# A change to a kernel

A Trainium2 kernel in Tile for eight cores. Each change is traced through the code before it is run; then its result is given, and at the end why.

## The inputs

From the reference program:

~~~python
kernel_name = 'mk_adaln_d1_jaxref_r8_272dc4'
~~~

The reference program's inputs, by name, type and shape, before any split over the cores:

~~~text
L0_attn_x: bfloat16 [8, 256, 256]
L0_attn_rms1_w: bfloat16 [256]
L0_attn_rms2_w: bfloat16 [256]
L0_attn_Wq: bfloat16 [256, 1536]
L0_attn_Wk: bfloat16 [256, 1536]
L0_attn_Wv: bfloat16 [256, 3072]
L0_attn_Wa: bfloat16 [256, 32]
L0_attn_Wb: bfloat16 [256, 32]
L0_attn_Wg: bfloat16 [256, 3072]
L0_attn_dt_bias: bfloat16 [32]
L0_attn_A_log: bfloat16 [32]
L0_attn_conv_q_w: bfloat16 [1536, 4]
L0_attn_conv_k_w: bfloat16 [1536, 4]
L0_attn_conv_v_w: bfloat16 [3072, 4]
L0_attn_gnorm_w: bfloat16 [96]
L0_attn_Wo: bfloat16 [3072, 256]
L0_attn_W1: bfloat16 [256, 704]
L0_attn_W3: bfloat16 [256, 704]
L0_attn_W2: bfloat16 [704, 256]
L0_ffn_gate_w: bfloat16 [256, 8]
L0_ffn_w1: bfloat16 [8, 256, 128]
L0_ffn_b1: bfloat16 [8, 128]
L0_ffn_w2: bfloat16 [8, 128, 256]
L0_ffn_b2: bfloat16 [8, 256]
L0_ffn_shared_w1: bfloat16 [256, 256]
L0_ffn_shared_b1: bfloat16 [256]
L0_ffn_shared_w2: bfloat16 [256, 256]
L0_ffn_shared_b2: bfloat16 [256]
L0_c: bfloat16 [8, 256]
L0_wmod: bfloat16 [256, 1536]
~~~

## The kernel

This version passes the check below. Parts that the changes do not touch are left out, as marked.

~~~python
from contextlib import ExitStack
from concourse import bass, mybir
F32 = mybir.dt.float32
BF = mybir.dt.bfloat16
I32 = mybir.dt.int32
AF = mybir.ActivationFunctionType
ALU = mybir.AluOpType
AX = mybir.AxisListType
# ... lines 9 to 15 stand in the diff
LN_EPS = 1e-5
def input_shard_spec():
    return {
        "L0_attn_x": (CORES, None, None),
        "L0_c": (CORES, None),
    }
def kernel(tc, ins, outs):
    nc = tc.nc
    out = outs[0][:, :, :]
    ins = {k: v[tuple(slice(None) for _ in v.shape)] for k, v in ins.items()}
    es = ExitStack()
    with es:
        const = es.enter_context(tc.tile_pool(name="const", bufs=1))
        work = es.enter_context(tc.tile_pool(name="work", bufs=2))
        grp = es.enter_context(tc.tile_pool(name="grp", bufs=1))
        rot = es.enter_context(tc.tile_pool(name="rot", bufs=3))
        psum = es.enter_context(tc.tile_pool(name="psum", bufs=2, space=bass.MemoryType.PSUM))
        _body(tc, nc, ins, out, const, work, grp, rot, psum)
def _body(tc, nc, ins, out, const, work, grp, rot, psum):
    NOSYNC = mybir.DependencyInfo(mybir.DependencyClass.NoSync, mybir.DependencyReason.DATA)
    V, S, G, PE = nc.vector, nc.scalar, nc.gpsimd, nc.tensor
    class Bank:
        def __init__(self, shape, dtype=F32, tag="d", bufs=4):
            self.t = psum.tile(shape, dtype, name="ps_" + tag, tag=tag, bufs=bufs)
            self.last = None
        def mm(self, o, lhsT, rhs, start=True, stop=True):
            i = PE.matmul(o, lhsT=lhsT, rhs=rhs, start=start, stop=stop, skip_group_check=True)
            self._chain(i)
        def tr(self, o, in_, ident):
            self._chain(PE.transpose(o, in_, ident))
        def _chain(self, i):
            if self.last is not None:
                tc.add_manual_dep(i.ins, self.last, NOSYNC, reason="bank order")
            self.last = i.ins.name
    def rsqrt(x, n, tag):
        y = work.tile([128, n], F32, name=tag + "y", tag=f"rsy{n}")
        t = work.tile([128, n], F32, name=tag + "t", tag=f"rst{n}")
        V.tensor_scalar(y[:].bitcast(I32), x.bitcast(I32), -0.5, 1597463007.0, ALU.mult, ALU.add)
        for it in range(3):
            V.tensor_tensor(t[:], x, y[:], ALU.mult)
            V.scalar_tensor_tensor(t[:], t[:], -0.5, y[:], ALU.mult, ALU.mult)
            V.scalar_tensor_tensor(x if it == 2 else y[:], t[:], 1.5, y[:], ALU.add, ALU.mult)
    def bc(ap, shape):
        return ap.to_broadcast(shape)
    xt = const.tile([128, 2, 256], BF, name="xt")
# ... lines 61 to 67 stand in the diff
    wab = const.tile([128, 2, 64], BF, name="wab")
    nc.sync.dma_start(out=wab[:, :, 0:32], in_=ins["L0_attn_Wa"].rearrange("(k p) n -> p k n", p=128))
    nc.sync.dma_start(out=wab[:, :, 32:64], in_=ins["L0_attn_Wb"].rearrange("(k p) n -> p k n", p=128))
    rms1 = const.tile([128, 2], BF, name="rms1")
    nc.sync.dma_start(out=rms1[:], in_=ins["L0_attn_rms1_w"].rearrange("(k p) -> p k", p=128))
    cwqk_in = const.tile([16, 2, 2, 192], BF, name="cwqk_in")
    nc.sync.dma_start(out=cwqk_in[:, 0], in_=ins["L0_attn_conv_k_w"].rearrange("(h r c) k -> h r (c k)", r=2, c=DK))
    nc.sync.dma_start(out=cwqk_in[:, 1], in_=ins["L0_attn_conv_q_w"].rearrange("(h r c) k -> h r (c k)", r=2, c=DK))
# ... lines 76 to 78 left out
    nc.sync.dma_start(out=dtb[:], in_=bc(ins["L0_attn_dt_bias"].unsqueeze(0), [128, 32]))
    alog = const.tile([128, 32], BF, name="alog")
    nc.sync.dma_start(out=alog[:], in_=bc(ins["L0_attn_A_log"].unsqueeze(0), [128, 32]))
# ... lines 82 to 85 left out
    def group_weights(g):
        wqk = grp.tile([128, 2, 2, 4, 2, 64], BF, name="wqk", bufs=2)
        st = grp.tile([128, 2, 2, 384], BF, name="wst", bufs=1)
        nc.sync.dma_start(out=st[:, 0], in_=wk_d[:, :, g * 384:(g + 1) * 384])
        nc.sync.dma_start(out=st[:, 1], in_=wq_d[:, :, g * 384:(g + 1) * 384])
        V.memset(wqk[:, :, :, :, :, 48:64], 0.0)
        for w in range(2):
            for k in range(2):
                V.tensor_copy(out=wqk[:, k, w, :, :, 0:48], in_=st[:, w, k].rearrange("p (h r c) -> p h r c", r=2, c=DK))
        wv = grp.tile([128, 2, 768], BF, name="wv", bufs=2)
        wg = grp.tile([128, 2, 768], BF, name="wg", bufs=2)
        nc.sync.dma_start(out=wv[:], in_=wv_d[:, :, g * 768:(g + 1) * 768])
        nc.sync.dma_start(out=wg[:], in_=wg_d[:, :, g * 768:(g + 1) * 768])
        return wqk, wv, wg
    gw = {0: group_weights(0), 1: group_weights(1)}
    wo = const.tile([128, 24, 256], BF, name="wo")
    wo_d = ins["L0_attn_Wo"].rearrange("(i p) n -> p i n", p=128)
    for i in range(2):
        nc.sync.dma_start(out=wo[:, i * 12:(i + 1) * 12], in_=wo_d[:, i * 12:(i + 1) * 12])
    gnw = const.tile([128, 3], BF, name="gnw")
    gn_d = ins["L0_attn_gnorm_w"].unsqueeze(1)
# ... lines 107 to 112 left out
    ident = const.tile([128, 128], BF, name="ident")
    G.affine_select(out=ident[:], in_=ones[:], pattern=[[1, 128]], compare_op=ALU.is_equal, fill=0.0, base=0, channel_multiplier=-1)
    triu = const.tile([128, 128], BF, name="triu")
    G.affine_select(out=triu[:], in_=ones[:], pattern=[[1, 128]], compare_op=ALU.is_ge, fill=0.0, base=0, channel_multiplier=-1)
    sfx = const.tile([128, 128], BF, name="sfx")
    G.affine_select(out=sfx[:], in_=ones[:], pattern=[[-1, 128]], compare_op=ALU.is_ge, fill=0.0, base=-1, channel_multiplier=1)
    blk1 = const.tile([128, 2], BF, name="blk1")
    V.memset(blk1[:], 0.0)
    V.memset(blk1[0:64, 0:1], 1.0)
    V.memset(blk1[64:128, 1:2], 1.0)
# ... lines 123 to 148 stand in the diff
    dL = [const.tile([128, 128], BF, name=f"dL{c}") for c in range(2)]
    dR = [const.tile([128, 32, 128], BF, name=f"dR{c}", tag=f"dR{c}") for c in range(2)]
    for c in range(2):
        S.copy(out=dR[c][0:96], in_=bc(dsel[:].unsqueeze(2), [96, 32, 128]))
        V.memset(dL[c][96:128], 1.0)
    cps = Bank([128, 2, 4, 16], BF)
    cwqk = const.tile([128, 16, 2, 4], BF, name="cwqk")
    V.memset(cwqk[:], 0.0)
    for w in range(2):
        for r in range(2):
            v = cwqk_in[:, w, r].rearrange("h (c k) -> h c k", k=4)
            for k in range(4):
                cps.tr(cps.t[r * 64:r * 64 + 48, w, k], v[:, :, k], ident[0:16, 0:16])
    for r in range(2):
        V.tensor_copy(out=cwqk[r * 64:r * 64 + 48], in_=cps.t[r * 64:r * 64 + 48].rearrange("p w k h -> p h w k"))
    cps = Bank([128, 4, 24], BF)
    cwv = const.tile([128, 24, 4], BF, name="cwv")
    v = cwv_in[:].rearrange("i (c k) -> i c k", k=4)
    for k in range(4):
        cps.tr(cps.t[:, k], v[:, :, k], ident[0:24, 0:24])
    V.tensor_copy(out=cwv[:], in_=cps.t[:].rearrange("p k i -> p i k"))
    cth = work.tile([128, 2], F32, name="cth")
    S.activation(cth[:], ct[:], AF.Tanh, scale=0.5)
    V.tensor_scalar(cth[:], cth[:], 0.5, 0.5, ALU.mult, ALU.add)
    cs = work.tile([128, 2], F32, name="cs")
    V.tensor_tensor(cs[:], cth[:], ct[:], ALU.mult)
    csb = const.tile([128, 2, 128], BF, name="csb")
    V.tensor_copy(out=csb[:], in_=bc(cs[:].unsqueeze(2), [128, 2, 128]))
    mod = const.tile([128, 6, 256], F32, name="mod")
    def mod_part(i):
        b = Bank([128, 512])
        for k in range(2):
            b.mm(b.t[:], csb[:, k], wmod[:, k, i * 512:(i + 1) * 512], start=k == 0, stop=k == 1)
        V.tensor_copy(out=mod[:, 2 * i:2 * i + 2], in_=b.t[:].rearrange("p (a d) -> p a d", a=2))
    def one_plus(i):
        V.tensor_scalar(mod[:, i], mod[:, i], 1.0, None, ALU.add)
    def clamp(i):
        a = work.tile([128, 256], F32, name="clampa", bufs=1)
        V.scalar_tensor_tensor(a[:], mod[:, i], -1.0, mod[:, i], ALU.mult, ALU.max)
        V.tensor_scalar(a[:], a[:], 0.25, None, ALU.max)
        s = work.tile([128, 256], F32, name="clamps", bufs=1)
        V.tensor_scalar(s[:], mod[:, i], 0.0, 2.0, ALU.is_ge, ALU.mult)
        V.tensor_scalar(s[:], s[:], -1.0, None, ALU.add)
        V.tensor_tensor(mod[:, i], a[:], s[:], ALU.mult)
    mod_part(0)
    one_plus(1)
    def ln_stats(src, tagp):
        st = work.tile([128, 6], F32, name=tagp + "st")
        V.bn_stats(out=st[:], in_=src)
        mv = work.tile([128, 2], F32, name=tagp + "mv")
        V.bn_aggr(out=mv[:], in_=st[:])
        return mv
    def layernorm_mod(dst, src, scale_i, shift_i, tagp):
        mv = ln_stats(src, tagp)
        rs = work.tile([128, 1], F32, name=tagp + "rs")
        V.tensor_scalar(rs[:], mv[:, 1:2], LN_EPS, None, ALU.add)
        rsqrt(rs[:], 1, tagp)
        V.tensor_scalar(dst, src, mv[:, 0:1], rs[:], ALU.subtract, ALU.mult)
        V.tensor_tensor(dst, dst, mod[:, scale_i], ALU.mult)
        V.tensor_tensor(dst, dst, mod[:, shift_i], ALU.add)
    def rms_scale(src, tagp):
        mv = ln_stats(src, tagp)
        ms = work.tile([128, 1], F32, name=tagp + "ms")
        V.tensor_tensor(ms[:], mv[:, 0:1], mv[:, 0:1], ALU.mult)
        V.tensor_tensor(ms[:], ms[:], mv[:, 1:2], ALU.add)
        V.tensor_scalar(ms[:], ms[:], RMS_EPS, None, ALU.add)
        rsqrt(ms[:], 1, tagp)
        return ms
    def transposed(dst, src, wcol):
        for k in range(2):
            b = Bank([128, 256], BF)
            for c in range(2):
                b.tr(b.t[:, c * 128:(c + 1) * 128], src[:, c, k * 128:(k + 1) * 128], ident[:])
            if wcol is None:
                V.tensor_copy(out=dst[:, k], in_=b.t[:])
            else:
                V.tensor_scalar(dst[:, k], b.t[:], wcol[:, k:k + 1], None, ALU.mult)
    h = const.tile([128, 2, 256], F32, name="h", tag="h")
    hr = work.tile([128, 2, 256], BF, name="hr", bufs=1)
    for c in range(2):
        layernorm_mod(h[:, c], xt[:, c], 1, 0, "ln1")
        ms = rms_scale(h[:, c], "r1")
        V.tensor_scalar(hr[:, c], h[:, c], ms[:], None, ALU.mult)
    hT = const.tile([128, 2, 256], BF, name="hT")
    rms1f = const.tile([128, 2], F32, name="rms1f")
    V.tensor_copy(out=rms1f[:], in_=rms1[:])
    rms2f = const.tile([128, 2], F32, name="rms2f")
    V.tensor_copy(out=rms2f[:], in_=rms2[:])
    transposed(hT, hr, rms1f)
    bab = Bank([128, 2, 64])
    for c in range(2):
        for k in range(2):
            bab.mm(bab.t[:, c], hT[:, k, c * 128:(c + 1) * 128], wab[:, k], start=k == 0, stop=k == 1)
    sp = work.tile([128, 2, 32], F32, name="sp")
    V.tensor_tensor(sp[:], bab.t[:, :, 0:32], bc(dtb[:].unsqueeze(1), [128, 2, 32]), ALU.add)
    beta = const.tile([128, 2, 32], F32, name="beta")
    S.activation(beta[:], bab.t[:, :, 32:64], AF.Tanh, scale=0.5)
    V.tensor_scalar(beta[:], beta[:], 0.5, 0.5, ALU.mult, ALU.add)
    S.activation(sp[:], sp[:], AF.Softplus)
    ea = work.tile([128, 32], F32, name="ea")
    S.activation(ea[:], alog[:], AF.Exp)
    gg = work.tile([128, 2, 32], F32, name="gg")
    V.tensor_tensor(gg[:], sp[:], bc(ea[:].unsqueeze(1), [128, 2, 32]), ALU.mult)
    V.tensor_scalar(gg[:], gg[:], -1.0, -88.0, ALU.mult, ALU.max)
    gp = const.tile([128, 2, 3, 32], BF, name="gp")
    gres = work.tile([128, 2, 32], F32, name="gres")
    V.tensor_copy(out=gp[:, :, 0], in_=gg[:])
    V.tensor_tensor(gres[:], gg[:], gp[:, :, 0], ALU.subtract)
    V.tensor_copy(out=gp[:, :, 1], in_=gres[:])
    V.tensor_tensor(gres[:], gres[:], gp[:, :, 1], ALU.subtract)
    V.tensor_copy(out=gp[:, :, 2], in_=gres[:])
    E = const.tile([128, 32, 2, 128], BF, name="E", tag="E")
    bcum = Bank([128, 2, 32])
    for i in range(3):
        bcum.mm(bcum.t[:, 0], sfx[:], gp[:, 0, i], start=i == 0, stop=i == 2)
    for i in range(3):
        bcum.mm(bcum.t[:, 1], triu[:], gp[:, 1, i], start=i == 0, stop=i == 2)
    ecum = const.tile([128, 2, 32], F32, name="ecum")
    S.activation(ecum[:], bcum.t[:], AF.Exp)
    for c in range(2):
        bG = Bank([96, 128])
        g3 = work.tile([128, 3, 3, 32], BF, name="g3")
        V.tensor_copy(out=g3[:], in_=bc(gp[:, c].unsqueeze(2), [128, 3, 3, 32]))
        for i in range(3):
            bG.mm(bG.t[:], g3[:, i].rearrange("p a h -> p (a h)"), triu[:], start=i == 0, stop=i == 2)
        par = work.tile([96, 128], BF, name="gpart", bufs=1)
        r1 = work.tile([96, 128], F32, name="gr1", bufs=1)
        V.tensor_copy(out=par[:], in_=bG.t[:])
        V.tensor_tensor(r1[:], bG.t[:], par[:], ALU.subtract)
        mid = work.tile([96, 128], BF, name="gmid", bufs=1)
        V.tensor_copy(out=mid[:], in_=r1[:])
        V.tensor_copy(out=par[32:64], in_=mid[32:64])
        V.tensor_tensor(r1[64:96], r1[64:96], mid[64:96], ALU.subtract)
        V.tensor_copy(out=par[64:96], in_=r1[64:96])
        V.tensor_scalar(dL[c][0:96], par[:], -1.0, None, ALU.mult)
        for i in range(3):
# ... lines 285 to 292 stand in the diff
                S.activation(E[:, h0:h0 + 4, c], b.t[:], AF.Exp)
    w13 = const.tile([128, 2, 2, INTER], BF, name="w13", tag="dR0")
    nc.sync.dma_start(out=w13[:, 0], in_=ins["L0_attn_W1"].rearrange("(k p) n -> p k n", p=128))
    nc.sync.dma_start(out=w13[:, 1], in_=ins["L0_attn_W3"].rearrange("(k p) n -> p k n", p=128))
    gwt = const.tile([128, 2, 8], BF, name="gwt")
# ... lines 298 to 310 left out
    nc.sync.dma_start(out=b2[:], in_=ins["L0_ffn_b2"][:, :])
    sb2 = const.tile([1, 256], BF, name="sb2")
    nc.sync.dma_start(out=sb2[:], in_=ins["L0_ffn_shared_b2"].unsqueeze(0))
    gnf = const.tile([128, 3], F32, name="gnf")
    V.tensor_copy(out=gnf[:], in_=gnw[:])
# ... lines 316 to 357 stand in the diff
            S.activation(kq[:, hl, 0:4].rearrange("p s t -> p (s t)"), cb.t[:].rearrange("p w t -> p (w t)"), AF.Silu)
            sq = rot.tile([128, 4, 128], BF, name="sq", bufs=2)
# ... lines 360 to 531 stand in the diff
    for c in range(2):
        ms = rms_scale(oacc[:, c], "r2")
# ... lines 534 to 543 stand in the diff
        sl = work.tile([128, 256], BF, name="sl")
        S.activation(sl[0:n], b.t[0:n, 0], AF.Silu)
        V.tensor_tensor(hid[0:n, i], sl[0:n], b.t[0:n, 1], ALU.mult)
    b = Bank([128, 2, 256])
    for c in range(2):
        for i in range(6):
            n = 128 if i < 5 else 64
            b.mm(b.t[:, c], hid[0:n, i, c * 128:(c + 1) * 128], w2[0:n, i], start=i == 0, stop=i == 5)
    x1 = const.tile([128, 2, 256], F32, name="x1", tag="h")
    V.tensor_tensor(x1[:], oacc[:], b.t[:], ALU.add)
    V.tensor_tensor(x1[:], x1[:], bc(mod[:, 2].unsqueeze(1), [128, 2, 256]), ALU.mult)
    V.tensor_tensor(x1[:], x1[:], xt[:], ALU.add)
    h2 = work.tile([128, 2, 256], F32, name="h2", tag="h2", bufs=1)
    h2b = work.tile([128, 2, 256], BF, name="h2b", bufs=1)
    for c in range(2):
        layernorm_mod(h2[:, c], x1[:, c], 4, 3, "ln2")
    V.tensor_copy(out=h2b[:], in_=h2[:])
    h2T = const.tile([128, 2, 256], BF, name="h2T")
    transposed(h2T, h2b, None)
    bl = Bank([128, 2, 8])
    for c in range(2):
        for k in range(2):
            bl.mm(bl.t[:, c], h2T[:, k, c * 128:(c + 1) * 128], gwt[:, k], start=k == 0, stop=k == 1)
    lg = work.tile([128, 2, 8], F32, name="lg")
    V.tensor_copy(out=lg[:], in_=bl.t[:])
    gates = work.tile([128, 2, 8], BF, name="gates")
    for c in range(2):
        top = work.tile([128, 8], F32, name="top")
        V.max(out=top[:], in_=lg[:, c])
        th = work.tile([128, 1], F32, name="th")
        V.tensor_tensor(th[:], top[:, 0:1], top[:, 1:2], ALU.subtract)
        S.activation(th[:], th[:], AF.Tanh, scale=0.5)
        p2 = work.tile([128, 1], F32, name="p2")
        V.tensor_scalar(p2[:], th[:], -0.5, 0.5, ALU.mult, ALU.add)
        ga = work.tile([128, 8], F32, name="ga")
        V.tensor_scalar(ga[:], lg[:, c], top[:, 0:1], th[:], ALU.is_ge, ALU.mult)
        V.tensor_scalar(ga[:], ga[:], p2[:], None, ALU.add)
        V.scalar_tensor_tensor(gates[:, c], lg[:, c], top[:, 1:2], ga[:], ALU.is_ge, ALU.mult)
    bt = Bank([8, 2, 128], BF)
    for c in range(2):
        bt.tr(bt.t[:, c], gates[:, c], ident[:])
    gT = work.tile([8, 2, 128], BF, name="gT")
    V.tensor_copy(out=gT[:], in_=bt.t[:])
    bb1 = Bank([128, 10], BF)
# ... lines 588 to 596 stand in the diff
        for j in range(2):
            S.activation(he[:, e2 * 2 + j], b.t[:, j], AF.Gelu, bias=b1t[:, e2 * 2 + j:e2 * 2 + j + 1])
        if e2 < 4:
            bg = Bank([128, 2, 2, 128])
            for j in range(2):
                for c in range(2):
                    bg.mm(bg.t[:, j, c], bc(gates[:, c, e2 * 2 + j:e2 * 2 + j + 1], [128, 128]), ident[:])
            V.tensor_tensor(he[:, e2 * 2:e2 * 2 + 2], he[:, e2 * 2:e2 * 2 + 2], bg.t[:].rearrange("p j c t -> p j (c t)"), ALU.mult)
    b = Bank([128, 2, 256])
    for c in range(2):
        b.mm(b.t[:, c], gT[:, c], b2[:], start=True, stop=False)
        b.mm(b.t[:, c], ones[0:1, :], sb2[:], start=False, stop=False)
        for e in range(10):
            b.mm(b.t[:, c], he[:, e, c * 128:(c + 1) * 128], we2[:, e], start=False, stop=e == 9)
    res = work.tile([128, 2, 256], F32, name="res", tag="h2", bufs=1)
    V.tensor_tensor(res[:], b.t[:], bc(mod[:, 5].unsqueeze(1), [128, 2, 256]), ALU.mult)
    mine = const.tile([128, 512], BF, name="mine")
    V.tensor_tensor(mine[:].rearrange("p (c d) -> p c d", c=2), res[:], x1[:], ALU.add)
    every = const.tile([128, 8, 512], BF, name="every", tag="E")
    with tc.collective(replica_groups=[list(range(8))], shared_outs=[every[:]], sems=1) as cc:
        (recv,) = cc.sems
        cc.remote_dma_broadcast_einops(every[:], mine[:], remote_sem=recv, repeat="R p f -> S p R f")
        cc.wait_inc(recv, 16, acquire=[every[:]])
    nc.sync.dma_start(out=out.rearrange("r (c p) d -> p r c d", p=128), in_=every[:].rearrange("p r (c d) -> p r c d", c=2))
~~~

## The check

Each version is built for the chip and then run in the instruction-level simulator with its race detector on. The run must end, and the outputs must be finite and agree with the reference within bounds. A version can fail by a data race, a semaphore race, a deadlock, NaN or inf, wrong values, a read of memory that it has not written, or a refusal by the build. The simulator fills memory that was never written with NaN and refuses most reads of bytes that still belong to an earlier tile. Tile gives a tile its slot at its first write; tiles of one tag take their slots in the order in which the code first writes them, while other ready work may be reordered; a deadlock over slots is found when the kernel is built.

## Change 1, to the kernel above

~~~diff
--- before.py
+++ after.py
@@ -9,7 +9,7 @@
 CORES = ("core_a", "core_b", "hbm")
 T, D = 256, 256
 H, DK, DV = 32, 48, 96
-NG, GH = 4, 8
+NG, GH = 8, 4
 INTER = 704
 RMS_EPS = 1e-5
 L2_EPS = 1e-6
@@ -61,7 +61,7 @@
     nc.sync.dma_start(out=xt[:], in_=ins["L0_attn_x"][0].rearrange("(a p) d -> p a d", p=128))
     ct = const.tile([128, 2], BF, name="ct")
     nc.sync.dma_start(out=ct[:], in_=ins["L0_c"][0].rearrange("(k p) -> p k", p=128))
-    wmod = grp.tile([128, 2, 1536], BF, name="wmod", tag="BP", bufs=2)
+    wmod = grp.tile([128, 2, 1536], BF, name="wmod", tag="wmod", bufs=1)
     wmod_d = ins["L0_wmod"].rearrange("(k p) n -> p k n", p=128)
     nc.sync.dma_start(out=wmod[:, :, 0:512], in_=wmod_d[:, :, 0:512])
     nc.sync.dma_start(out=wmod[:, :, 512:1536], in_=wmod_d[:, :, 512:1536])
@@ -123,26 +123,20 @@
     neg = const.tile([128, 4, 128], BF, name="neg")
     V.memset(neg[:], 0.0)
     G.affine_select(out=neg[:], in_=neg[:], pattern=[[0, 4], [1, 128]], compare_op=ALU.is_ge, fill=-30000.0, base=0, channel_multiplier=-1)
-    hsel = const.tile([8, 4, 128], BF, name="hsel")
+    hsel = const.tile([4, 2, 128], BF, name="hsel")
     V.memset(hsel[:], 1.0)
     G.affine_select(out=hsel[:].rearrange("p a (r c) -> p (a r) c", r=2), in_=hsel[:].rearrange("p a (r c) -> p (a r) c", r=2),
-                    pattern=[[1, 8], [0, 64]], compare_op=ALU.is_equal, fill=0.0, base=0, channel_multiplier=-1)
+                    pattern=[[1, 4], [0, 64]], compare_op=ALU.is_equal, fill=0.0, base=0, channel_multiplier=-1)
     wmask = const.tile([128, 7, 64], BF, name="wmask")
     V.memset(wmask[:], -1.0)
     for n in range(7):
         wm = wmask[:, n].rearrange("p (a b) -> p a b", b=1 << n)
         G.affine_select(out=wm, in_=wm, pattern=[[-(2 << n), 64 >> n], [0, 1 << n]], compare_op=ALU.is_ge, fill=0.0, base=-(1 << n), channel_multiplier=1)
         G.affine_select(out=wm, in_=wm, pattern=[[2 << n, 64 >> n], [0, 1 << n]], compare_op=ALU.is_ge, fill=0.0, base=(2 << n) - 1, channel_multiplier=-1)
-    pidx = const.tile([128, 7], I32, name="pidx")
-    G.iota(pidx[:], pattern=[[0, 7]], base=0, channel_multiplier=1)
-    pbit = const.tile([128, 7], I32, name="pbit")
-    for n in range(7):
-        V.tensor_scalar(pbit[:, n:n + 1], pidx[:, n:n + 1], n, 1, ALU.logical_shift_right, ALU.bitwise_and)
-    rmask = const.tile([128, 7], F32, name="rmask")
-    V.tensor_scalar(rmask[:], pbit[:], -1.0, 1.0, ALU.mult, ALU.add)
-    Wbuf = [const.tile([128, 16, 128], BF, name=f"Wn{i}") for i in range(2)]
+    Wbuf = [[const.tile([128, 8, 128], BF, name=f"Wn{i}_{n}") for n in range(7)] for i in range(2)]
     for i in range(2):
-        V.memset(Wbuf[i][:].bitcast(F32), 0.0)
+        for n in range(7):
+            G.memset(Wbuf[i][n][:].bitcast(F32), 0.0)
     dsel = const.tile([96, 32], BF, name="dsel")
     for i in range(3):
         G.affine_select(out=dsel[32 * i:32 * i + 32], in_=ones[32 * i:32 * i + 32, 0:32], pattern=[[1, 32]], compare_op=ALU.is_equal, fill=0.0, base=0, channel_multiplier=-1)
@@ -285,8 +279,7 @@
             nc.sync.dma_start(out=dR[c][96 + i:97 + i], in_=par[32 * i:32 * i + 32, :])
     for g in range(NG):
         for c in range(2):
-            for hf in range(2):
-                h0 = g * GH + hf * 4
+            for h0 in (g * GH,):
                 b = Bank([128, 4, 128])
                 b.mm(b.t[:], dL[c][0:99], dR[c][0:99, h0:h0 + 4], start=True, stop=False)
                 b.mm(b.t[:], ident[:], neg[:], start=False, stop=True)
@@ -316,42 +309,40 @@
     wov = wo[:].rearrange("p (a i) n -> p a i n", i=3)
     for i in range(3):
         V.tensor_scalar(wov[:, :, i], wov[:, :, i], gnf[:, i:i + 1], None, ALU.mult)
-    mod_part(1)
-    mod_part(2)
-    one_plus(4)
-    clamp(2)
-    clamp(5)
     NPB = 4
     pbuf = [const.tile([128, 2, 259], BF, name=f"pbuf{i}") for i in range(NPB)]
     for p in pbuf:
         V.memset(p[:, :, 0:3], 0.0)
     pcnt = [0]
-    def proj_pair(l0, l1):
-        b = Bank([128, 2, 256], tag="p", bufs=2)
-        for w, lh in ((0, l0), (1, l1)):
-            for k in range(2):
-                b.mm(b.t[:, w], lh(k), hT[:, k], start=k == 0, stop=k == 1)
-        p = pbuf[pcnt[0] % NPB]
-        if pcnt[0] % 2 == 0:
-            S.copy(out=p[:, :, 3:259], in_=b.t[:])
+    def next_p():
+        pcnt[0] += 1
+        return pbuf[pcnt[0] % NPB]
+    oacc = const.tile([128, 2, 256], F32, name="oacc")
+    st = [dict() for _ in range(NG)]
+    def conv(g):
+        me = st[g]
+        if g % 2 == 0:
+            me["w"] = gw.pop(g // 2)
+            if g // 2 + 2 < NG // 2:
+                gw[g // 2 + 2] = group_weights(g // 2 + 2)
         else:
-            V.tensor_copy(out=p[:, :, 3:259], in_=b.t[:])
-        pcnt[0] += 1
-        return p
-    oacc = const.tile([128, 2, 256], F32, name="oacc")
-    for g in range(NG):
-        wqk, wv, wg = gw.pop(g)
-        if g + 2 < NG:
-            gw[g + 2] = group_weights(g + 2)
-        kq = grp.tile([128, 4, 8, 128], BF, name="kq", tag="kq", bufs=2)
-        bss = Bank([128, 4, 4, 2])
-        for hl in range(4):
-            hp = g * 4 + hl
+            me["w"] = st[g - 1]["w"]
+        wqk, wv, wg = me["w"]
+        kq = me["kq"] = grp.tile([128, 2, 8, 128], BF, name="kq", tag="kq", bufs=3)
+        bss = Bank([128, 2, 4, 2], tag="s", bufs=1)
+        for hl in range(2):
+            hp = g * 2 + hl
+            wl = (g % 2) * 2 + hl
             dg = rot.tile([128, 8, 128], BF, name="dgqk", tag="dgqk", bufs=3)
             G.affine_select(out=dg[:], in_=bc(cwqk[:, hp].rearrange("p w k -> p (w k)").unsqueeze(2), [128, 8, 128]),
                             pattern=[[0, 8], [1, 128]], compare_op=ALU.is_equal, fill=0.0, base=0, channel_multiplier=-1)
-            p = proj_pair(*[(lambda k, w=w, hl=hl, wqk=wqk: wqk[:, k, w, hl].rearrange("p r c -> p (r c)")) for w in range(2)])
-            cb = Bank([128, 2, 256], tag="c", bufs=2)
+            b = Bank([128, 2, 256], tag="pc", bufs=3)
+            for w in range(2):
+                for k in range(2):
+                    b.mm(b.t[:, w], wqk[:, k, w, wl].rearrange("p r c -> p (r c)"), hT[:, k], start=k == 0, stop=k == 1)
+            p = next_p()
+            S.copy(out=p[:, :, 3:259], in_=b.t[:])
+            cb = Bank([128, 2, 256], tag="pc", bufs=3)
             for w in range(2):
                 for k in range(4):
                     cb.mm(cb.t[:, w], dg[:, w * 4 + k], p[:, w, k:k + 256], start=k == 0, stop=k == 3)
@@ -360,172 +351,216 @@
             G.tensor_tensor(sq[:], kq[:, hl, 0:4], kq[:, hl, 0:4], ALU.mult)
             for s in range(4):
                 bss.mm(bss.t[:, hl, s], sq[:, s], blk1[:])
+            yield
+        vt = me["vt"] = grp.tile([128, 2, 384], BF, name="vt", bufs=3)
+        gt = me["gt"] = grp.tile([128, 2, 384], BF, name="gt", bufs=3)
+        o0 = (g % 2) * 384
+        ps, dvs = [], []
+        for j in range(3):
+            dv = rot.tile([128, 4, 128], BF, name="dgv", tag="dgv", bufs=4)
+            G.affine_select(out=dv[:], in_=bc(cwv[:, g * 3 + j].unsqueeze(2), [128, 4, 128]),
+                            pattern=[[0, 4], [1, 128]], compare_op=ALU.is_equal, fill=0.0, base=0, channel_multiplier=-1)
+            dvs.append(dv)
+        for js in ((0, 1), (2,)):
+            b = Bank([128, 2, 256], tag="pc", bufs=3)
+            for w, j in enumerate(js):
+                for k in range(2):
+                    b.mm(b.t[:, w], wv[:, k, o0 + j * 128:o0 + (j + 1) * 128], hT[:, k], start=k == 0, stop=k == 1)
+            p = next_p()
+            S.copy(out=p[:, 0:len(js), 3:259], in_=b.t[:, 0:len(js)])
+            ps += [p[:, w] for w in range(len(js))]
+        yield
         hs = slice(g * GH, (g + 1) * GH)
-        rk = grp.tile([128, 2, 4, 2], F32, name="rk", bufs=2)
+        rk = grp.tile([128, 2, 2, 2], F32, name="rk", bufs=2)
         V.tensor_scalar(rk[:], bss.t[:, :, 0:2].rearrange("p h c r -> p c h r"), L2_EPS, None, ALU.add)
-        rsqrt(rk[:].rearrange("p c h r -> p (c h r)"), 16, "rk")
+        epsq = me["epsq"] = grp.tile([128, 2, 4], F32, name="epsq", bufs=3)
+        V.tensor_scalar(epsq[:].rearrange("p c (h r) -> p c h r", r=2), bss.t[:, :, 2:4].rearrange("p h c r -> p c h r"),
+                        L2_EPS, float(DK) * RMS_EPS, ALU.add, ALU.mult)
+        rsqrt(rk[:].rearrange("p c h r -> p (c h r)"), 8, "rk")
         rkf = rk[:].rearrange("p c h r -> p c (h r)")
-        brk = grp.tile([128, 2, 8], F32, name="brk", bufs=2)
+        brk = grp.tile([128, 2, 4], F32, name="brk", bufs=2)
         V.tensor_tensor(brk[:], beta[:, :, hs], rkf, ALU.mult)
-        st2 = grp.tile([128, 4, 8], BF, name="st2", bufs=2)
+        st2 = grp.tile([128, 4, 4], BF, name="st2", bufs=2)
         V.tensor_tensor(st2[:, 0:2], brk[:], rkf, ALU.mult)
         V.tensor_tensor(st2[:, 2], st2[:, 1], ecum[:, 1, hs], ALU.mult)
         V.tensor_copy(out=st2[:, 3], in_=ecum[:, 1, hs])
-        epsq = grp.tile([128, 2, 8], F32, name="epsq", bufs=2)
-        V.tensor_scalar(epsq[:].rearrange("p c (h r) -> p c h r", r=2), bss.t[:, :, 2:4].rearrange("p h c r -> p c h r"),
-                        L2_EPS, float(DK) * RMS_EPS, ALU.add, ALU.mult)
-        bst = Bank([8, 4, 128], BF)
+        for c in range(2):
+            cb = Bank([128, 384], tag="pc", bufs=3)
+            for j in range(3):
+                for k in range(4):
+                    cb.mm(cb.t[:, j * 128:(j + 1) * 128], ps[j][:, c * 128 + k:c * 128 + k + 128], dvs[j][:, k], start=k == 0, stop=k == 3)
+            S.activation(vt[:, c], cb.t[:], AF.Silu)
+            vv = vt[:, c].rearrange("p (h v) -> p h v", v=DV)
+            G.tensor_tensor(vv, vv, bc(brk[:, c].unsqueeze(2), [128, 4, DV]), ALU.mult)
+            yield
+        bst = Bank([4, 4, 128], BF, tag="s", bufs=1)
         for s in range(4):
             bst.tr(bst.t[:, s], st2[:, s], ident[:])
-        st2T = grp.tile([8, 4, 128], BF, name="st2T", bufs=2)
+        st2T = grp.tile([4, 4, 128], BF, name="st2T", bufs=2)
         V.tensor_copy(out=st2T[:], in_=bst.t[:])
-        for hl in range(4):
-            b = Bank([128, 4, 128])
+        for hl in range(2):
+            b = Bank([128, 4, 128], tag="pc", bufs=3)
             b.mm(b.t[:], hsel[:, hl], st2T[:])
             V.tensor_tensor(kq[:, hl, 4:6], kq[:, hl, 0:2], b.t[:, 0:2], ALU.mult)
             V.tensor_tensor(kq[:, hl, 6:8], kq[:, hl, 1:4:2], b.t[:, 2:4], ALU.mult)
-        vt = grp.tile([128, 2, 768], BF, name="vt", bufs=2)
-        gt = grp.tile([128, 2, 768], BF, name="gt", bufs=2)
-        for hf in range(2):
-            cbs = [Bank([128, 384], tag="c", bufs=2) for _ in range(2)]
-            i0 = g * 6 + hf * 3
-            for j in range(3):
-                i = i0 + j
-                dv = rot.tile([128, 4, 128], BF, name="dgv", tag="dgv", bufs=3)
-                G.affine_select(out=dv[:], in_=bc(cwv[:, i].unsqueeze(2), [128, 4, 128]),
-                                pattern=[[0, 4], [1, 128]], compare_op=ALU.is_equal, fill=0.0, base=0, channel_multiplier=-1)
-                b = Bank([128, 256], tag="p", bufs=2)
-                for k in range(2):
-                    b.mm(b.t[:], wv[:, k, (hf * 3 + j) * 128:(hf * 3 + j + 1) * 128], hT[:, k], start=k == 0, stop=k == 1)
-                p = pbuf[pcnt[0] % NPB]
-                if pcnt[0] % 2 == 0:
-                    S.copy(out=p[:, 0, 3:259], in_=b.t[:])
-                else:
-                    V.tensor_copy(out=p[:, 0, 3:259], in_=b.t[:])
-                pcnt[0] += 1
-                for c in range(2):
-                    for k in range(4):
-                        cbs[c].mm(cbs[c].t[:, j * 128:(j + 1) * 128], p[:, 0, c * 128 + k:c * 128 + k + 128], dv[:, k], start=k == 0, stop=k == 3)
-            for c in range(2):
-                S.activation(vt[:, c, hf * 384:(hf + 1) * 384], cbs[c].t[:], AF.Silu)
-            for c in range(2):
-                b = Bank([128, 384], tag="p", bufs=2)
-                for k in range(2):
-                    b.mm(b.t[:], hT[:, k, c * 128:(c + 1) * 128], wg[:, k, hf * 384:(hf + 1) * 384], start=k == 0, stop=k == 1)
-                S.activation(gt[:, c, hf * 384:(hf + 1) * 384], b.t[:], AF.Silu)
+            yield
         for c in range(2):
-            vv = vt[:, c].rearrange("p (h v) -> p h v", v=DV)
-            G.tensor_tensor(vv, vv, bc(brk[:, c].unsqueeze(2), [128, 8, DV]), ALU.mult)
+            b = Bank([128, 384], tag="pc", bufs=3)
+            for k in range(2):
+                b.mm(b.t[:], hT[:, k, c * 128:(c + 1) * 128], wg[:, k, o0:o0 + 384], start=k == 0, stop=k == 1)
+            S.activation(gt[:, c], b.t[:], AF.Silu)
+        yield
+    def delta(g):
+        me = st[g]
+        kq, vt, gt, epsq = me["kq"], me["vt"], me["gt"], me["epsq"]
+        hs = slice(g * GH, (g + 1) * GH)
+        X = grp.tile([128, 8, 128], BF, name="X", bufs=2)
+        Y = grp.tile([128, 8, 128], BF, name="Y", bufs=2)
+        idv = ident[:].rearrange("p (a w) -> p a w", w=2)
+        id0, id1 = (bc(idv[:, :, w].unsqueeze(1), [128, 8, 64]) for w in range(2))
+        G.tensor_copy(out=X[:, :, 1::2], in_=id1)
+        G.tensor_copy(out=Y[:, :, 0::2], in_=id0)
         BP = grp.tile([128, GH, 2, 2, 128], BF, name="BP", tag="BP", bufs=2)
-        for hl in range(4):
+        for hl in range(2):
             for r in range(2):
                 b = Bank([128, 2, 2, 128])
                 for c in range(2):
                     b.mm(b.t[:, c], kq[r * 64:(r + 1) * 64, hl, c], kq[r * 64:(r + 1) * 64, hl, 2 + c:6:2])
                 hh = 2 * hl + r
                 V.tensor_tensor(BP[:, hh], b.t[:], bc(E[:, g * GH + hh].unsqueeze(2), [128, 2, 2, 128]), ALU.mult)
-        X = grp.tile([128, 16, 128], BF, name="X", bufs=2)
-        Y = grp.tile([128, 16, 128], BF, name="Y", bufs=2)
-        G.tensor_copy(out=X[:], in_=bc(ident[:].unsqueeze(1), [128, 16, 128]))
-        G.tensor_copy(out=Y[:], in_=bc(ident[:].unsqueeze(1), [128, 16, 128]))
+            yield
         for n in range(7):
             bsz = 1 << n
             nb = 64 // bsz
-            Wn = Wbuf[n % 2]
-            def half(t, q, which):
+            Wn = Wbuf[g % 2][n]
+            def half(t, which, q=slice(None)):
                 return t.rearrange("p q (a w b) -> p q a w b", w=2, b=bsz)[:, q, :, which]
-            for q8 in range(2):
-                qs = slice(q8 * 8, q8 * 8 + 8)
-                b = Bank([128, 8, 64])
+            def flat(t, q=slice(None)):
+                return t[:, q].rearrange("p q (a b) -> p q a b", b=bsz)
+            b = Bank([128, 8, 64])
+            for q in range(8):
+                rhs = idv[:, :, 0].unsqueeze(2) if n == 0 else half(X[:], 0, q)
+                b.mm(b.t[:, q].rearrange("p (a b) -> p a b", b=bsz), BP[:, q // 2, q % 2, 1], rhs)
+            if n < 5:
+                V.tensor_tensor(half(Wn[:], 0), flat(b.t[:]), bc(wmask[:, n].rearrange("p (a b) -> p a b", b=bsz).unsqueeze(1), [128, 8, nb, bsz]), ALU.mult)
+            else:
+                for a in range(nb):
+                    rows = slice((2 * a + 1) * bsz, (2 * a + 2) * bsz)
+                    S.activation(half(Wn[:], 0)[rows, :, a], flat(b.t[:])[rows, :, a], AF.Copy, scale=-1.0)
+            bx = None
+            if n == 0:
+                V.tensor_tensor(X[:, :, 0::2], Wn[:, :, 0::2], id0, ALU.add)
+            elif n < 6:
+                bx = Bank([128, 8, 64])
+                bx.mm(flat(bx.t[:]), ident[:], half(X[:], 0), start=True, stop=False)
                 for q in range(8):
-                    qq = q8 * 8 + q
-                    rhs = ident[:].rearrange("p (a w b) -> p a w b", w=2, b=bsz)[:, :, 0] if n == 0 else half(X[:], qq, 0)
-                    b.mm(b.t[:, q].rearrange("p (a b) -> p a b", b=bsz), BP[:, qq // 2, qq % 2, 1], rhs)
-                bv = b.t[:].rearrange("p q (a b) -> p q a b", b=bsz)
-                V.tensor_tensor(half(Wn[:], qs, 0), bv, bc(wmask[:, n].rearrange("p (a b) -> p a b", b=bsz).unsqueeze(1), [128, 8, nb, bsz]), ALU.mult)
-                bx = None
-                if n == 0:
-                    V.tensor_tensor(half(X[:], qs, 0), half(X[:], qs, 0), half(Wn[:], qs, 0), ALU.add)
-                elif n < 6:
-                    bx = Bank([128, 8, 64])
-                    for q in range(8):
-                        qq = q8 * 8 + q
-                        bx.mm(bx.t[:, q].rearrange("p (a b) -> p a b", b=bsz), Y[:, qq], half(Wn[:], qq, 0))
-                by = Bank([128, 8, 64])
-                for q in range(8):
-                    qq = q8 * 8 + q
-                    rhs = ident[:].rearrange("p (a w b) -> p a w b", w=2, b=bsz)[:, :, 1] if n == 0 else half(Y[:], qq, 1)
-                    by.mm(by.t[:, q].rearrange("p (a b) -> p a b", b=bsz), Wn[:, qq], rhs)
-                if bx is not None:
-                    V.tensor_tensor(half(X[:], qs, 0), half(X[:], qs, 0), bx.t[:].rearrange("p q (a b) -> p q a b", b=bsz), ALU.add)
-                V.scalar_tensor_tensor(half(Y[:], qs, 1), by.t[:].rearrange("p q (a b) -> p q a b", b=bsz), rmask[:, n:n + 1], half(Y[:], qs, 1), ALU.mult, ALU.add)
-        dl = grp.tile([128, 2, 8, DV], BF, name="dl", bufs=1)
-        for hf in range(2):
+                    bx.mm(bx.t[:, q].rearrange("p (a b) -> p a b", b=bsz), Y[:, q], half(Wn[:], 0, q), start=False, stop=True)
+            by = Bank([128, 8, 64])
+            by.mm(flat(by.t[:]), ident[:], id1.unsqueeze(3) if n == 0 else half(Y[:], 1), start=True, stop=False)
+            for q in range(8):
+                rhs = idv[:, :, 1].unsqueeze(2) if n == 0 else half(Y[:], 1, q)
+                by.mm(by.t[:, q].rearrange("p (a b) -> p a b", b=bsz), Wn[:, q], rhs, start=False, stop=True)
+            if bx is not None:
+                S.copy(out=half(X[:], 0), in_=flat(bx.t[:]))
+            if n % 2 == 0:
+                V.tensor_copy(out=half(Y[:], 1), in_=flat(by.t[:]))
+            else:
+                S.copy(out=half(Y[:], 1), in_=flat(by.t[:]))
+            yield
+        dl = grp.tile([128, 2, 4, DV], BF, name="dl", bufs=2)
+        b = Bank([128, 4, DV])
+        for q in range(4):
+            b.mm(b.t[:, q], Y[:, q * 2], vt[:, 0, q * DV:(q + 1) * DV])
+        S.copy(out=dl[:, 0], in_=b.t[:])
+        bk = Bank([128, 2, 128], BF)
+        for hl in range(2):
+            bk.tr(bk.t[:, hl], kq[:, hl, 0], ident[:])
+        kt = grp.tile([128, 4, 64], BF, name="kt", bufs=2)
+        V.tensor_tensor(kt[:], bk.t[:].rearrange("p h (r c) -> p (h r) c", c=64), bc(ecum[:, 0, hs].unsqueeze(2), [128, 4, 64]), ALU.mult)
+        S1 = grp.tile([128, 2, 2, DV], BF, name="S1", bufs=2)
+        G.memset(S1[:].bitcast(F32), 0.0)
+        yield
+        b = Bank([128, 2, 2 * DV])
+        for hl in range(2):
+            b.mm(b.t[:, hl], kt[:, 2 * hl:2 * hl + 2].rearrange("p r c -> p (r c)"), dl[:, 0, 2 * hl:2 * hl + 2].rearrange("p r v -> p (r v)"))
+        V.tensor_copy(out=S1[0:64, :, 0], in_=b.t[0:64, :, 0:DV])
+        S.copy(out=S1[64:128, :, 1], in_=b.t[64:128, :, DV:2 * DV])
+        yield
+        rhs1 = grp.tile([128, 384], BF, name="rhs1", bufs=2)
+        b = Bank([128, 2, 2 * DV])
+        for hl in range(2):
+            b.mm(b.t[:, hl], kq[:, hl, 6], S1[:, hl].rearrange("p r v -> p (r v)"))
+        V.tensor_tensor(rhs1[:], vt[:, 1], b.t[:].rearrange("p q v -> p (q v)"), ALU.subtract)
+        yield
+        b = Bank([128, 4, DV])
+        for q in range(4):
+            b.mm(b.t[:, q], Y[:, q * 2 + 1], rhs1[:, q * DV:(q + 1) * DV])
+        S.copy(out=dl[:, 1], in_=b.t[:])
+        yield
+        og = grp.tile([128, 2, 384], BF, name="og", bufs=2)
+        oss = work.tile([128, 2, 4], F32, name="oss")
+        for c in range(2):
             b = Bank([128, 4, DV])
             for q in range(4):
-                hh = hf * 4 + q
-                b.mm(b.t[:, q], Y[:, hh * 2], vt[:, 0, hh * DV:(hh + 1) * DV])
-            V.tensor_copy(out=dl[:, 0, hf * 4:hf * 4 + 4], in_=b.t[:])
-        bk = Bank([128, 4, 128], BF)
-        for hl in range(4):
-            bk.tr(bk.t[:, hl], kq[:, hl, 0], ident[:])
-        kt = grp.tile([128, 8, 64], BF, name="kt", bufs=1)
-        V.tensor_tensor(kt[:], bk.t[:].rearrange("p h (r c) -> p (h r) c", c=64), bc(ecum[:, 0, hs].unsqueeze(2), [128, 8, 64]), ALU.mult)
-        S1 = grp.tile([128, 4, 2, DV], BF, name="S1", bufs=1)
-        G.memset(S1[:], 0.0)
-        for hf in range(2):
-            b = Bank([128, 2, 2 * DV])
-            for q in range(2):
-                hl = hf * 2 + q
-                b.mm(b.t[:, q], kt[:, 2 * hl:2 * hl + 2].rearrange("p r c -> p (r c)"), dl[:, 0, 2 * hl:2 * hl + 2].rearrange("p r v -> p (r v)"))
-            for r in range(2):
-                V.tensor_copy(out=S1[r * 64:(r + 1) * 64, hf * 2:hf * 2 + 2, r], in_=b.t[r * 64:(r + 1) * 64, :, r * DV:(r + 1) * DV])
-        rhs1 = grp.tile([128, 768], BF, name="rhs1", bufs=1)
-        for hf in range(2):
-            b = Bank([128, 2, 2 * DV])
-            for q in range(2):
-                hl = hf * 2 + q
-                b.mm(b.t[:, q], kq[:, hl, 6], S1[:, hl].rearrange("p r v -> p (r v)"))
-            V.tensor_tensor(rhs1[:, hf * 384:(hf + 1) * 384], vt[:, 1, hf * 384:(hf + 1) * 384], b.t[:].rearrange("p q v -> p (q v)"), ALU.subtract)
-        for hf in range(2):
-            b = Bank([128, 4, DV])
-            for q in range(4):
-                hh = hf * 4 + q
-                b.mm(b.t[:, q], Y[:, hh * 2 + 1], rhs1[:, hh * DV:(hh + 1) * DV])
-            V.tensor_copy(out=dl[:, 1, hf * 4:hf * 4 + 4], in_=b.t[:])
-        og = grp.tile([128, 2, 768], BF, name="og", bufs=1)
+                if c == 1 and q % 2 == 0:
+                    b.mm(b.t[:, q:q + 2], kq[:, q // 2, 7], S1[:, q // 2], start=True, stop=False)
+                b.mm(b.t[:, q], BP[:, q, c, 0], dl[:, c, q], start=c == 0, stop=True)
+            osq = work.tile([128, 4, DV], BF, name="osq")
+            S.activation(osq[:], b.t[:], AF.Square)
+            V.tensor_reduce(oss[:, c], osq[:], AX.X, ALU.add)
+            V.tensor_tensor(og[:, c], b.t[:].rearrange("p q v -> p (q v)"), gt[:, c], ALU.mult)
+        yield
+        V.scalar_tensor_tensor(oss[:], oss[:], 1.0 / DV, epsq[:], ALU.mult, ALU.add)
+        rsqrt(oss[:].rearrange("p c h -> p (c h)"), 8, "o")
         for c in range(2):
-            oss = work.tile([128, 8], F32, name="oss")
             ogv = og[:, c].rearrange("p (h v) -> p h v", v=DV)
-            for hf in range(2):
-                hv = slice(hf * 4, hf * 4 + 4)
-                b = Bank([128, 4, DV])
-                for q in range(4):
-                    hh = hf * 4 + q
-                    if c == 1 and q % 2 == 0:
-                        hl = hh // 2
-                        b.mm(b.t[:, q:q + 2], kq[:, hl, 7], S1[:, hl], start=True, stop=False)
-                    b.mm(b.t[:, q], BP[:, hh, c, 0], dl[:, c, hh], start=c == 0, stop=True)
-                osq = work.tile([128, 4, DV], BF, name="osq")
-                S.activation(osq[:], b.t[:], AF.Square)
-                V.tensor_reduce(oss[:, hv], osq[:], AX.X, ALU.add)
-                V.tensor_tensor(ogv[:, hv], b.t[:], gt[:, c].rearrange("p (h v) -> p h v", v=DV)[:, hv], ALU.mult)
-            V.scalar_tensor_tensor(oss[:], oss[:], 1.0 / DV, epsq[:, c], ALU.mult, ALU.add)
-            rsqrt(oss[:], 8, "o")
-            G.tensor_tensor(ogv, ogv, bc(oss[:].unsqueeze(2), [128, 8, DV]), ALU.mult)
-        ogT = grp.tile([128, 6, 2, 128], BF, name="ogT", bufs=1)
-        for i3 in range(2):
-            b = Bank([128, 3, 2, 128], BF)
-            for i in range(3):
-                for c in range(2):
-                    b.tr(b.t[:, i, c], og[:, c, (i3 * 3 + i) * 128:(i3 * 3 + i + 1) * 128], ident[:])
-            S.copy(out=ogT[:, i3 * 3:i3 * 3 + 3], in_=b.t[:])
-        b = Bank([128, 2, 256])
-        for c in range(2):
-            for i in range(6):
-                b.mm(b.t[:, c], ogT[:, i, c], wo[:, g * 6 + i], start=i == 0, stop=i == 5)
-        V.tensor_tensor(oacc[:], (h if g == 0 else oacc)[:], b.t[:], ALU.add)
-    we2 = grp.tile([128, 10, 256], BF, name="we2", tag="BP", bufs=2)
+            G.tensor_tensor(ogv, ogv, bc(oss[:, c].unsqueeze(2), [128, 4, DV]), ALU.mult)
+        yield
+        b = Bank([128, 3, 2, 128], BF)
+        for i in range(3):
+            for c in range(2):
+                b.tr(b.t[:, i, c], og[:, c, i * 128:(i + 1) * 128], ident[:])
+        ogT = me["ogT"] = grp.tile([128, 3, 2, 128], BF, name="ogT", bufs=3)
+        S.copy(out=ogT[:], in_=b.t[:])
+        yield
+        if g % 2 == 1:
+            b = Bank([128, 2, 256])
+            for c in range(2):
+                for i in range(6):
+                    b.mm(b.t[:, c], st[g - 1 + i // 3]["ogT"][:, i % 3, c], wo[:, (g - 1) * 3 + i], start=i == 0, stop=i == 5)
+            V.tensor_tensor(oacc[:], (h if g == 1 else oacc)[:], b.t[:], ALU.add)
+        yield
+    def late_mod():
+        mod_part(1)
+        yield
+        mod_part(2)
+        yield
+        one_plus(4)
+        clamp(2)
+        clamp(5)
+        yield
+    for _ in conv(0):
+        pass
+    cur = {}
+    extra = late_mod()
+    for k in range(NG + 1):
+        if k < NG:
+            cur[k] = delta(k)
+        cv = conv(k + 1) if k + 1 < NG else None
+        for i in range(9):
+            if k - 1 in cur:
+                next(cur[k - 1], None)
+            if k in cur:
+                next(cur[k], None)
+            if cv is not None:
+                next(cv, None)
+            if k == 2:
+                next(extra, None)
+        for x in (cv, cur.get(k - 1)):
+            if x is not None:
+                for _ in x:
+                    pass
+    we2 = grp.tile([128, 10, 256], BF, name="we2", tag="we2", bufs=1)
     nc.sync.dma_start(out=we2[:, 0:8], in_=ins["L0_ffn_w2"].rearrange("e p n -> p e n"))
     nc.sync.dma_start(out=we2[:, 8:10], in_=ins["L0_ffn_shared_w2"].rearrange("(e p) n -> p e n", p=128))
     ff = work.tile([128, 2, 256], BF, name="ff", bufs=1)
@@ -534,10 +569,10 @@
         V.tensor_scalar(ff[:, c], oacc[:, c], ms[:], None, ALU.mult)
     ffT = const.tile([128, 2, 256], BF, name="ffT")
     transposed(ffT, ff, rms2f)
-    hid = grp.tile([128, 6, 256], BF, name="hid", tag="kq", bufs=2)
+    hid = grp.tile([128, 6, 256], BF, name="hid", tag="late", bufs=2)
     for i in range(6):
         n = 128 if i < 5 else 64
-        b = Bank([128, 2, 256], tag="c", bufs=2)
+        b = Bank([128, 2, 256], tag="pc", bufs=3)
         for w in range(2):
             for k in range(2):
                 b.mm(b.t[0:n, w], w13[:, w, k, i * 128:i * 128 + n], ffT[:, k], start=k == 0, stop=k == 1)
@@ -588,9 +623,9 @@
     bb1.tr(bb1.t[:], b1in[:], ident[0:10, 0:10])
     b1t = const.tile([128, 10], F32, name="b1t")
     V.tensor_copy(out=b1t[:], in_=bb1.t[:])
-    he = grp.tile([128, 10, 256], BF, name="he", tag="kq", bufs=2)
+    he = grp.tile([128, 10, 256], BF, name="he", tag="late", bufs=2)
     for e2 in range(5):
-        b = Bank([128, 2, 256], tag="c", bufs=2)
+        b = Bank([128, 2, 256], tag="pc", bufs=3)
         for j in range(2):
             for k in range(2):
                 b.mm(b.t[:, j], we1[:, k, e2 * 2 + j], h2T[:, k], start=k == 0, stop=k == 1)
~~~

### Trace

1. The diff in order.
- Constants: `NG, GH = 8, 4`; a group now covers four heads.
- `wmod` leaves tag BP (bufs=2) for its own tag wmod, bufs=1.
- `hsel` becomes [4, 2, 128], with the select pattern 4 wide.
- `pidx`, `pbit`, `rmask` go; `Wbuf` becomes 2 x 7 tiles [128, 8, 128], zeroed on GpSimd.
- The E loop has one pass of four heads per group.
- The group loop becomes generators `conv` and `delta`, interleaved by a driver. PSUM tags become d (bufs 4), pc (3), s (1). `kq`, `vt`, `gt`, `epsq`, `ogT` take bufs=3; `dgv` takes 4.
- X and Y are accumulated through PE with an identity matmul; `late_mod` runs within k == 2.
- `we2` gets its own tag; `hid` and `he` share the new tag late, bufs=2; their banks use pc.

2. PSUM count: d 4 + pc 3 + s 1 = 8 banks. Before: d 4 + p 2 + c 2 = 8. Each tile is at most 2 KiB ([128, 8, 64] F32 is 2048 bytes). It fits exactly.

3. Is the single s slot a cycle in `conv`? `bss` is first written in the hl loop and read by `rk` and `epsq`; `bst` follows in the same generator after both reads and is read by `st2T`. The next `conv` begins after that. Each writer waits only on earlier code, so the slot rotates without a cycle.

4. Group weights: `gw = {0:..., 1:...}`; conv(0) pops 0 and loads 2, conv(2) pops 1 and loads 3, conv(4) pops 2, and conv(6) pops 3. Odd groups take `st[g - 1]["w"]`. wqk for index 2 needs the slot of index 0, whose last readers are conv(0) and conv(1). The call in conv(0) writes `wqk` in code before conv(0) reads slot 0. A third allocation with bufs=2 would then wait on reads that come later in code. The old loop also popped g = 0 and made group 2 before reading `wqk` of group 0, on the same two slots. On the PE the readers do not depend on the new writes, and the loads sit on the SP queue. The new writes on Vector (`V.memset(wqk...)`) wait for conv(0) and conv(1) reads, while conv(1) needs Vector work; the scheduler may place other ready work first, so this is not a cycle by itself.

5. Write coverage: `X[:, :, 1::2]` gets the odd identity columns and `V.tensor_tensor(X[:, :, 0::2], Wn[:, :, 0::2], id0, ALU.add)` at n == 0 fills the even ones before X is read at n = 1. For Y, `0::2` gets even columns, and `half(Y[:], 1)` at n = 0 is the odd ones, written from `by`, whose n = 0 operands use `id1` and `idv` rather than Y. All bytes are written before the first read.

6. Wn halves: each level n has its own tile, and only `half(Wn, 0)` is written after the memset, so the other half stays zero. Thus `Wn @ Y` alters only rows where it should, which is what `rmask` did on output rows: row selection is made by Wn as lhsT, whose zero columns give zero output rows. For n >= 5 only the rows with bit n set are written, with scale -1; the other rows stay zero from the memset. At n = 5 the rows are 32:64 and 96:128; at n = 6, 64:128. Legal starts, same values as `wmask`.

7. SBUF growth must be added, because `Wbuf` went from 2 x 4096 to 14 x 2048 bytes. Changes per partition:
- Wbuf 8192 to 28672: +20480.
- wmod now separate: +6144.
- BP 2 x 8192 to 2 x 4096, plus own we2 5120: -3072.
- kq 2 x 8192 to 3 x 4096, plus late 2 x 5120: +6144.
- vt and gt 12288 to 9216: -3072.
- X and Y 16384 to 8192: -8192.
- ogT 3072 to 4608: +1536; dgv +1024; hsel -512.
- dl, kt, S1, rhs1, og: halved tiles with doubled bufs, zero change.
Net: +20480 bytes, apart from a few hundred bytes of small tiles.

8. Is there room? Printed const tiles after the change, padded to 32 bytes: xt 1024, wab 256, cwqk_in 1536, wo 12288, ident/triu/sfx 768, neg 1024, hsel 512, wmask 896, Wbuf 28672, dL 512, dR 16384, cwqk 256, cwv 192, csb 512, mod 6144, h 2048, hT 1024, beta 256, gp 384, E 16384, ecum 256, sb2 512, pbuf 4224, oacc 2048, ffT 1024, h2T 1024, mine 1024, with ct, rms1, alog, gnw, blk1, dsel, rms1f, rms2f, gwt, gnf, b1t 448. Sum: 101632.

9. grp: wqk 8192, wst 3072, wv and wg 12288, wmod 6144, kq 12288, vt and gt 9216, rk/epsq/brk/st2 288, st2T 2048, X and Y 8192, BP 8192, dl 3072, kt 1024, S1 1536, rhs1 1536, og 3072, ogT 4608, we2 5120, late 10240. Sum: 100128. rot: dgqk 6144 + sq 2048 + dgv 4096 = 12288. work: roughly 15800 (h2 2048, clampa and clamps 2048, osq 1536, sp/gg/gres 1536, g3 1152, and 1024 each for hr, ff, h2b, sl, gT, and smaller ones).

10. Total: 101632 + 100128 + 12288 + about 15800 = about 229850 bytes, before the unprinted `ones`, `dtb`, `cwv_in`, `rms2`, `b2`, `b1in` and any of `we1`, `w2` that has its own slot. The Trainium skill's SBUF page gives 224 KiB active less 16 KiB of descriptor scratch, about 208 KiB or 212992 bytes. The excess is about 16.9 KB, far beyond rounding, and the printed total also exceeds 229376, the whole active size. As a cross-check, the passing version comes to about 209370 printed, which leaves about 3500 for the unprinted tiles: consistent with a version that fits about 208 KiB, but it cannot take 20480 more.

11. Can slots be reused to save this? All four SBUF pools stay open through `_body`, const has bufs=1, and each Wbuf name is its own tag inside const. wmod and late have tags no other tile shares. Nothing is returned.

12. Remaining places: `S1` bitcast to F32 has an even element count; `G` operands are all in SBUF; `hid` and `he` take the two late slots. `mod` 2 to 5 are written by `late_mod` within k == 2 (four steps, nine trips) before their reads at x1, layernorm 2 and `res`. None of these fails.

13. The riskiest finding is the space sum: it is independent of schedule and is met when the pools are laid out, before any instruction runs. The forecast is that the build will refuse the kernel for lack of SBUF space; the remaining doubt lies in the unseen tile lines and the exact padding.

Verdict before the run: the build refuses it (chance of passing: 10 in 100).

### Result

The version was refused by the build.

~~~text
ValueError: Not enough space for pool "grp" with 97.78125 kb per partition, max_allocated=0 in MemoryType.SB. There was 90.5 kb per partition left
Pool allocated at kernel.py:30
~~~

## Trying a fix

Steps 7 to 10 found it. Pool "grp" wants 97.78125 kb, step 9's 100128 bytes, with 90.5 kb left; "rot" likely needs 12288 more, so 19744 must go. Both `Wbuf` sets (14336), `we2` beside `wmod`, and the second late slot (5120 each) are never needed at once.

~~~diff
--- before.py
+++ after.py
@@ -134,8 +134,7 @@
         G.affine_select(out=wm, in_=wm, pattern=[[-(2 << n), 64 >> n], [0, 1 << n]], compare_op=ALU.is_ge, fill=0.0, base=-(1 << n), channel_multiplier=1)
         G.affine_select(out=wm, in_=wm, pattern=[[2 << n, 64 >> n], [0, 1 << n]], compare_op=ALU.is_ge, fill=0.0, base=(2 << n) - 1, channel_multiplier=-1)
-    Wbuf = [[const.tile([128, 8, 128], BF, name=f"Wn{i}_{n}") for n in range(7)] for i in range(2)]
-    for i in range(2):
-        for n in range(7):
-            G.memset(Wbuf[i][n][:].bitcast(F32), 0.0)
+    Wbuf = [const.tile([128, 8, 128], BF, name=f"Wn{n}") for n in range(7)]
+    for n in range(7):
+        G.memset(Wbuf[n][:].bitcast(F32), 0.0)
     dsel = const.tile([96, 32], BF, name="dsel")
     for i in range(3):
@@ -433,5 +432,5 @@
             bsz = 1 << n
             nb = 64 // bsz
-            Wn = Wbuf[g % 2][n]
+            Wn = Wbuf[n]
             def half(t, which, q=slice(None)):
                 return t.rearrange("p q (a w b) -> p q a w b", w=2, b=bsz)[:, q, :, which]
@@ -561,5 +560,5 @@
                 for _ in x:
                     pass
-    we2 = grp.tile([128, 10, 256], BF, name="we2", tag="we2", bufs=1)
+    we2 = grp.tile([128, 10, 256], BF, name="we2", tag="wmod", bufs=1)
     nc.sync.dma_start(out=we2[:, 0:8], in_=ins["L0_ffn_w2"].rearrange("e p n -> p e n"))
     nc.sync.dma_start(out=we2[:, 8:10], in_=ins["L0_ffn_shared_w2"].rearrange("(e p) n -> p e n", p=128))
@@ -570,5 +569,5 @@
     ffT = const.tile([128, 2, 256], BF, name="ffT")
     transposed(ffT, ff, rms2f)
-    hid = grp.tile([128, 6, 256], BF, name="hid", tag="late", bufs=2)
+    hid = grp.tile([128, 6, 256], BF, name="hid", tag="late", bufs=1)
     for i in range(6):
         n = 128 if i < 5 else 64
@@ -624,5 +623,5 @@
     b1t = const.tile([128, 10], F32, name="b1t")
     V.tensor_copy(out=b1t[:], in_=bb1.t[:])
-    he = grp.tile([128, 10, 256], BF, name="he", tag="late", bufs=2)
+    he = grp.tile([128, 10, 256], BF, name="he", tag="late", bufs=1)
     for e2 in range(5):
         b = Bank([128, 2, 256], tag="pc", bufs=3)
~~~

The patch frees 24576 bytes against 19744, leaving about 4800. All levels of one group precede the next group's in code, and each level has its own tile, of which every group writes the same part, so one `Wbuf` set keeps its zeros and only adds waits. `wmod` is last read at k == 2, and `hid` before `he` is written, so no slot cycle arises. The risk is a fault in the new pipeline that the space error hid, such as the group weights' slots or the `X` and `Y` accumulation. Chance of passing: 84 in 100.

The patched version passed the check.

The pass confirms that the smaller layout fits and that one `Wbuf` set, reused by every group, gives right values in the simulator; the patched version was not run on a chip. It cures the space fault. It gives up the alternating `Wbuf` sets, so a group's level waits for the previous group's use of that tile, `we2` waits for `wmod`, and `he` waits for `hid`. The figure for "rot" counts its printed tiles and assumes that the left-out lines hold no other.

## Why change 1 failed

The deciding rule comes from the message: a pool must fit in what the others leave. The Trainium skill's SBUF page gives about 208 KiB usable per partition. Before the change, `wmod` and `we2` lay in BP's slots and `hid` and `he` in kq's, and the two `Wbuf` tiles of 4096 bytes served all levels in turn, with `rmask` covering for what other levels had left in them. The change puts fourteen tiles of 2048 bytes in their place, which adds 20480 bytes in const and leaves less for grp.

On a chip. The build refuses this version, so no program exists and nothing reaches a chip.

The trace in hindsight. The forecast was right. Steps 7 to 10 decided it, and step 7's net of 20480 recounts correctly. Step 11's "wmod and late have tags no other tile shares" is loosely put for late: `hid` and `he` share it, as step 1 says. Step 12's "four steps" is loose: `late_mod` has three yields, and a fourth call only ends it. Step 10 rests on an estimate of "about 15800" for work and on left-out tiles; its verdict did not need them exact. The patched version passes with the weight order of step 4, the single s slot of step 3 and the masks of step 6 unchanged, which settles those doubts for the simulator.

To carry over. When a change splits shared scratch into per-level tiles and gives tiles that shared a tag their own, add up every pool in bytes at the new shapes and buffer counts, and set the growth against what the passing version had left.
